# A change to a kernel

A Trainium2 kernel in raw Bass. Each change is traced through the code before it is run; then its result is given, and at the end why.

## The kernel

This version passes the check below. Parts that the changes do not touch are left out, as marked.

~~~python
import concourse.bass as bass
from concourse import mybir
from contextlib import ExitStack
def block_kernel(nc, x, w, const, out):
    F32 = mybir.dt.float32
    F32R = mybir.dt.float32r
    U32 = mybir.dt.uint32
    ALU = mybir.AluOpType
    ACT = mybir.ActivationFunctionType
    AX = mybir.AxisListType
    P = 128
    SEQS, LEN, E = x.shape
    T = LEN // P
# ... lines 14 to 16 left out
    EXPERTS, PER_BANK = 16, 4
    UNITS_B = T * EXPERTS // PER_BANK
    HEADS, D = 16, 64
    PAIRS = HEADS // 2
    INNER = HEADS * D
    BLK = 512
    BLOCKS = 3 * INNER // BLK
    HALF = D // 2
    QUAD = P // HALF
    QUADS = HEADS // QUAD
    HID_T = 512 // P
    LAYERS = 4
    CHUNKS = 4
    CHUNK = SEQS * T // CHUNKS
    LA, MOE, SA, FFN = range(LAYERS)
    ctx = ExitStack()
    with ctx:
        def sb(name, shape, dt=F32):
            return ctx.enter_context(nc.sbuf_tensor(name, shape, dt))
        def sem(name):
            return ctx.enter_context(nc.semaphore(name))
# ... lines 38 to 53 left out
        iota = sb("iota", [P, EXPERTS])
        own = sb("own", [P, EXPERTS])
# ... lines 56 to 60 left out
        centT = sb("centT", [P, EXPERTS])
        ix8 = sb("ix8", [P, T, 8], U32)
        ebias = sb("ebias", [P, EXPERTS])
# ... lines 64 to 71 left out
        wF = sb("wF", [P, (2 + 2 * HID_T) * HID_T * P])
        w1T, w2T = wF[:, 0:HID_T * P], wF[:, HID_T * P:2 * HID_T * P]
        h1T, h2T = (wF[:, (2 + k * HID_T) * HID_T * P:(2 + (k + 1) * HID_T) * HID_T * P]
# ... lines 75 to 80 left out
        first_set, second_set, third_set = ExitStack(), ExitStack(), ExitStack()
        def carver(work, size):
            top = [0]
            def carve(*shape):
                n = 1
                for s in shape:
                    n *= s
                a = work[:, top[0]:top[0] + n]
                top[0] += n
                assert top[0] <= size
                names = "abcde"[:len(shape)]
                if len(shape) > 1:
                    a = a.rearrange(f"p ({' '.join(names)}) -> p {' '.join(names)}",
                                    **{c: s for c, s in zip(names, shape)})
                return a
            return carve
        MOE_WORK, LA_WORK = 4200, 11900
        WrT = first_set.enter_context(nc.sbuf_tensor("WrT", [P, EXPERTS * E], F32))
        moe_work = first_set.enter_context(nc.sbuf_tensor("moe_work", [P, MOE_WORK], F32))
        sel = first_set.enter_context(nc.sbuf_tensor("sel", [P, EXPERTS, P], F32R))
        gT = first_set.enter_context(nc.sbuf_tensor("gT", [P, 2, LEN], F32R))
# ... lines 102 to 107 stand in the diff
                  + 3 * HEADS * T)
        MOE_END = EXPERTS * E + MOE_WORK + EXPERTS * P + 2 * LEN + 2 * E
        assert SECOND >= MOE_END + LA_WORK + 3 * INNER
        work2 = second_set.enter_context(nc.sbuf_tensor("work2", [P, SECOND], F32))
        w_hi = second_set.enter_context(nc.sbuf_tensor("w_hi", [P, 3 * INNER], F32R))
        w_lo = second_set.enter_context(nc.sbuf_tensor("w_lo", [P, 3 * INNER], F32R))
        sx_hi = second_set.enter_context(nc.sbuf_tensor("sx_hi", [P, 2, LEN], F32R))
        sx_lo = second_set.enter_context(nc.sbuf_tensor("sx_lo", [P, 2, LEN], F32R))
        second_set.close()
        THIRD = 2 * 2 * 2 * LEN + 3 * HID_T * LEN + 2 * T * E
        work3 = third_set.enter_context(nc.sbuf_tensor("work3", [P, THIRD], F32))
        def pair(name, *shape):
            return [third_set.enter_context(nc.sbuf_tensor(f"{name}_{part}", [P, *shape], F32R))
                    for part in ("hi", "lo")]
        h2S = pair("h2", HID_T, HID_T * P)
        hS, f1S = pair("fh", HID_T, LEN), pair("ff", HID_T, LEN)
        third_set.enter_context(nc.sbuf_tensor("gap", [P, SECOND - THIRD - 2 * (HID_T * HID_T * P + 2 * HID_T * LEN)],
                                               F32))
        w1S, w2S = pair("w1", HID_T * P), pair("w2", HID_T * P)
        h1S, xS = pair("h1", HID_T, HID_T * P), pair("fx", LEN)
# ... lines 128 to 133 left out
        bank = [ctx.enter_context(nc.psum_tensor(f"bank{b}", [P, BLK], F32)) for b in range(8)]
# ... lines 135 to 144 left out
        x_ready = [sem(f"x_ready{l}") for l in (LA, MOE)]
        a_qk, a_v = sem("a_qk"), sem("a_v")
        y_ready = [sem(f"y_ready{l}") for l in range(LAYERS)]
# ... lines 148 to 165 left out
        def i_is(i, *ns):
            return isinstance(i, int) and i in ns
        class Chain:
            def __init__(self, eng, s, per_step):
                self.eng, self.s, self.n = eng, s, per_step
            def begin(self, i):
                self.i, self.k = i, 0
            def mark(self, ins):
                ins.then_inc(self.s, 1)
                self.k += 1
            def need(self, back=0):
                self.eng.wait_ge(self.s, reached(self.i * self.n + self.k - back))
            def need_apart(self):
                wait_apart(self.eng, self.s, self.i * self.n + self.k, s_x[0], 16)
            def end(self):
                assert self.k == self.n, (self.k, self.n)
# ... lines 182 to 199 left out
        def norm_vector(dve, r, ch, y_of, y_count=1, fine=False):
            def stats(src):
                for t in range(T):
                    ch.mark(nc.vector.bn_stats(stat[:, t, :], src(t)))
            def aggregate(i, p):
                ch.need_apart()
# ... lines 206 to 208 left out
            def post_stats(i, p):
                dve.wait_ge(y_ready[r - 1], (i + 1) * y_count)
                stats(lambda t: y_of(p)[:, t, :])
            def post_apply(i, p):
                dve.wait_ge(n_rstd[r], i * ROUNDS[r] + 1)
                dve.wait_ge(n_x[r], reached(i))
                for t in range(T):
                    ins = nc.vector.tensor_scalar(yn[:, t, :], y_of(p)[:, t, :], mv[:, t, 0:1],
                                                  rstd[:, t:t + 1], ALU.subtract, ALU.mult)
                ins.then_inc(n_yn[r], 1)
            def pre_stats(k):
                def piece(i, p):
# ... lines 221 to 223 left out
                    else:
                        ch.need()
# ... lines 226 to 232 left out
            def pre_apply(k):
                final = k == PRE[r] - 1
                def piece(i, p):
# ... lines 236 to 238 left out
                    for t in range(T):
                        src = tile_of(X, i, t).rearrange("p a e -> p (a e)") if k == 0 else xa[:, t, :]
                        ins = nc.vector.tensor_scalar((xn if final else xa)[:, t, :], src, mv[:, t, 0:1],
                                                      rstd[:, t:t + 1], ALU.subtract, ALU.mult)
                        if not final:
                            ch.mark(ins)
# ... lines 245 to 253 left out
        def rstd_pool(pool, r, i, k):
            wait_apart(pool, n_stats[r], i * ROUNDS[r] + k + 1, s_nhalf, 1)
            nc.gpsimd.tensor_scalar(ve[:, :], mv[:, :, 1], EPS, None, ALU.add).then_inc(p_chain[r], 1)
            pool.wait_ge(p_chain[r], i * ROUNDS[r] + k + 1)
            nc.gpsimd.tensor_tensor(rstd[:, :], ve[:, :], nhalf[:, 0:T], ALU.pow).then_inc(n_rstd[r], 1)
# ... lines 259 to 262 left out
        def norm_pool(pool, r, i, k):
            rstd_pool(pool, r, i, k)
# ... lines 265 to 286 left out
        carve = carver(la_work, LA_WORK)
# ... lines 288 to 315 left out
        def la_qk_tensor(pe, i, p):
            pe.wait_ge(x_ready[LA], i + 1)
# ... lines 318 to 321 left out
        def la_v_tensor(pe, i, p):
            pe.wait_ge(x_ready[LA], i + 1)
# ... lines 324 to 328 left out
        def la_feat_vector(dve, i, p, part):
            if part == 0:
# ... lines 331 to 366 left out
        def la_mask_vector(dve, i, g, t):
            u = 2 * g + t
            tri4 = tri[:, :].rearrange("p (o l) -> p o l", o=1).to_broadcast([P, LA_PER_GROUP, P])
            dve.wait_ge(a_s, UNITS_A * i + u + 1)
            dve.wait_ge(a_nd, reached(G4 * i + g - 1))
            nc.vector.tensor_tensor(at[:, u % 4, :, :], SC[u % 4][:, :].rearrange("p (j l) -> p j l", j=LA_PER_GROUP),
                                    tri4, ALU.mult).then_inc(a_m, 1)
# ... lines 374 to 385 left out
        def la_state_vector(dve, i):
            dve.wait_ge(a_sg, i + 1)
            dve.wait_ge(a_nd, reached(G4 * i))
            nc.vector.tensor_tensor(state, STB, sm[:, :, :].rearrange("p h c -> p (h c)"), ALU.mult)\
# ... lines 390 to 406 left out
        def la_divide_vector(dve, i):
# ... lines 408 to 413 left out
            nc.vector.tensor_tensor(
                o.rearrange("p t (h c) -> p (t h) c", c=LA_D), NH[:, :, 0:LA_D],
                rden.rearrange("p (h c) -> p h c", c=1).to_broadcast([P, T * LA_HEADS, LA_D]), ALU.mult)\
# ... lines 417 to 425 left out
        def la_turn_scalar(act, i):
            act.wait_ge(a_ot, i + 1)
            act.wait_ge(y_ready[LA], reached(i))
            nc.scalar.activation(oT, TB[:, 0:LEN], ACT.Copy).then_inc(a_oT, 1)
        def la_out_tensor(pe, i):
# ... lines 431 to 434 left out
            ins.then_inc(y_ready[LA], 1)
# ... lines 436 to 453 left out
        def first_apply_vector(dve, c):
# ... lines 455 to 457 left out
            for k in range(CHUNK):
                ins = nc.vector.tensor_scalar(zxn[:, c % 2, k, :], X[:, c * CHUNK + k, :],
                                              zmv[:, c % 2, k, 0:1], zrstd[:, c % 2, k:k + 1],
                                              ALU.subtract, ALU.mult)
# ... lines 462 to 484 left out
        LA_LAG = 2
        carve = carver(moe_work, MOE_WORK)
        zr = carve(T, EXPERTS)
        t8 = carve(T, 8)
        ixf = carve(T, 2)
        nm = carve(T)
        ez = carve(T, EXPERTS)
        zs = carve(T)
# ... lines 493 to 499 stand in the diff
        XPAIRS = EXPERTS // 2
        RB, XB, YB_M = bank[1], bank[2:6], bank[6:8]
        DVE_PAIRS, FAR = 3 * XPAIRS // 4, 3
        def moe_y(p):
            return YB_M[p][:, 0:T * E].rearrange("p (t e) -> p t e", t=T)
        def pairs_done(i, k):
            return DVE_PAIRS * i + 3 * (k // 4) + k % 4 + 1
        def far_done(i, k):
# ... lines 508 to 511 left out
        y_ready[MOE] = b_main
        def moe_router_tensor(pe, i, p):
            pe.wait_ge(x_ready[MOE], i + 1)
            pe.wait_ge(b_lo, reached(i))
            for t in range(T):
                ins = nc.tensor.matmul(RB[:, t * EXPERTS:(t + 1) * EXPERTS], xT[:, p, t * P:(t + 1) * P],
                                       centT[:, :], start=True, stop=True)
            ins.then_inc(b_z, 1)
        def moe_gates_tensor(pe, i, p):
            pe.wait_ge(b_g, i + 1)
# ... lines 522 to 528 stand in the diff
                dve.wait_ge(b_z, i + 1)
                bias = ebias[:, :].rearrange("p (o e) -> p o e", o=1).to_broadcast([P, T, EXPERTS])
                dve.wait_ge(b_e, reached(i))
                ch.mark(nc.vector.tensor_tensor(zr, RB[:, 0:T * EXPERTS].rearrange("p (t e) -> p t e", t=T),
                                                bias, ALU.add))
            elif part == 1:
                ch.need_apart()
                for t in range(T):
                    ch.mark(nc.vector.max(t8[:, t, :], zr[:, t, :]))
            elif part == 2:
                ch.need_apart()
                nc.vector.tensor_scalar(nm, t8[:, :, 0], -1.0, None, ALU.mult).then_inc(b_nm, 1)
                for t in range(T):
                    ch.mark(nc.vector.max_index(ix8[:, t, :], t8[:, t, :], zr[:, t, :]))
# ... lines 543 to 565 stand in the diff
        def moe_router_scalar(act, i, p):
            act.wait_ge(b_nm, i + 1)
            act.wait_ge(b_g, reached(i))
            for t in range(T):
                nc.scalar.activation(ez[:, t, :], zr[:, t, :], ACT.Exp, bias=nm[:, t:t + 1],
                                     accum_out=zs[:, t:t + 1])
            for t in range(T):
                ins = nc.scalar.activation(e2[:, t, :], t8[:, t, 0:2], ACT.Exp, bias=nm[:, t:t + 1])
            ins.then_inc(b_e, 1)
        def moe_gates_scalar(act, i, p):
            act.wait_ge(b_gt, i + 1)
            act.wait_ge(b_gk, reached(XPAIRS * (i - 1)))
            act.wait_ge(b_sh, reached(i - 1))
            nc.scalar.activation(gT[:, p, :], RB[:, 256:256 + LEN], ACT.Copy).then_inc(b_gs, 1)
# ... lines 580 to 583 left out
        def moe_spread_tensor(pe, i, p, k):
            if k == 0:
                pe.wait_ge(b_lo, i + 1)
            if k % 4 == FAR:
                pe.wait_ge(b_ge, reached(far_done(i, k) - 1))
            else:
                pe.wait_ge(b_xg, reached(pairs_done(i, k) - 3))
            for e in range(2):
                ins = nc.tensor.matmul(XB[k % 4][:, e * LEN:(e + 1) * LEN], sel[:, 2 * k + e, :], gT[:, p, :],
                                       start=True, stop=True)
            ins.then_inc(b_gk, 1)
        def moe_scaled_vector(dve, i, k):
            dve.wait_ge(b_main, reached(XPAIRS * i + k - 3))
            wait_apart(dve, b_gk, XPAIRS * i + k + 1, s_x[0], 16)
            x2 = seq_cols(XnT, i).rearrange("p (o l) -> p o l", o=1).to_broadcast([P, 2, LEN])
            nc.vector.tensor_tensor(xg[:, k % 4, :].rearrange("p (o l) -> p o l", o=2),
                                    XB[k % 4][:, :].rearrange("p (o l) -> p o l", o=2), x2, ALU.mult)\
# ... lines 601 to 605 left out
        def moe_far_pool(pool, i, k):
            pool.wait_ge(b_main, reached(XPAIRS * i + k - 3))
            wait_apart(pool, b_ge, far_done(i, k), s_nhalf, 1)
            x2 = seq_cols(XnT, i).rearrange("p (o l) -> p o l", o=1).to_broadcast([P, 2, LEN])
            nc.gpsimd.tensor_tensor(xg[:, k % 4, :].rearrange("p (o l) -> p o l", o=2),
                                    gs.rearrange("p (o l) -> p o l", o=2), x2, ALU.mult).then_inc(b_xgp, 1)
# ... lines 612 to 619 left out
            ins.then_inc(b_sh, 1)
        def moe_pair_tensor(pe, i, p, k):
            if k % 4 == FAR:
                pe.wait_ge(b_xgp, far_done(i, k))
            else:
                pe.wait_ge(b_xg, pairs_done(i, k))
            for e in range(2):
                for t in range(T):
                    x_ = xg[:, k % 4, e * LEN + t * P:e * LEN + (t + 1) * P]
# ... lines 629 to 638 stand in the diff
        oTs = carve(2, PAIRS, LEN)
        assert MOE_END <= 3 * QUAD * T * LEN + 2 * PAIRS * LEN
        nmax = carve(HEADS, T)
        psum_ = carve(HEADS, T)
        prec = carve(HEADS, T)
        V = carve(2, T, INNER)
        QT = carve(2, QUADS, 2 * LEN)
        KT = carve(2, QUADS, 2 * LEN)
        rc = carve(2, BLK)
# ... lines 648 to 650 left out
        c_s, c_max, c_exp, c_rec, c_pn, c_pna, c_t, c_pta, c_ptv, c_v, c_oe, c_y = (
            sem(n) for n in ("c_s", "c_max", "c_exp", "c_rec", "c_pn", "c_pna", "c_t", "c_pta", "c_ptv", "c_v", "c_oe", "c_y"))
        c_whi, c_w, c_xhi, c_x = (sem(n) for n in ("c_whi", "c_w", "c_xhi", "c_x"))
# ... lines 654 to 663 left out
        def sa_weights_pool(pool, part):
            for b in range(BLOCKS):
                c = slice(b * BLK, (b + 1) * BLK)
                if part == 0:
# ... lines 668 to 689 left out
        def sa_unit_tensor(pe, i, p, a, kind, bank_):
            if a == 0 and kind == KINDS[0]:
                pe.wait_ge(c_x, i + 1)
            if kind == "v":
                t, b = a // 2, a % 2
                tokens, columns = slice(t * P, (t + 1) * P), slice(2 * INNER + b * BLK, 2 * INNER + (b + 1) * BLK)
                ins = split_product(bank_[:, :], (sx_hi[:, p, tokens], sx_lo[:, p, tokens]),
                                    (w_hi[:, columns], w_lo[:, columns]), True, True)
            else:
                for s in range(2):
                    c0 = "qk".index(kind) * INNER + (2 * a + s) * P
# ... lines 701 to 703 left out
        def sa_rope_vector(dve, i, a, kind, bank_, part):
            ru = 2 * a + "qk".index(kind)
            src = bank_[:, :].rearrange("p (s l) -> p s l", s=2)
            if part == 0:
                dve.wait_ge(c_junit, units_done(i, a, kind))
                dve.wait_ge(c_rope, reached(i * ROPES + ru - 1))
                table = rope_cos[:, :].rearrange("p (o l) -> p o l", o=1).to_broadcast([P, 2, LEN])
# ... lines 711 to 714 left out
            if kind == "q":
                ins = nc.vector.scalar_tensor_tensor(dst, src, D ** -0.5, table, ALU.mult, ALU.mult)
            else:
                ins = nc.vector.tensor_tensor(dst, src, table, ALU.mult)
            if part == 1:
# ... lines 720 to 729 left out
        def sa_scores_tensor(pe, i, p, a):
            n = i * QUADS + a
            pe.wait_ge(c_rope, ropes_done(i, a, "k"))
            pe.wait_ge(c_exp, QUAD * n)
            for t in range(T):
                for s in range(2):
                    for j in range(QUAD):
# ... lines 737 to 742 left out
        def sa_max_vector(dve, i, a, j):
            n = i * QUADS + a
            dve.wait_ge(c_s, QUAD * n + j + 1)
            nc.vector.tensor_reduce(nmax[:, QUAD * a + j, :], SB_[j][:, :].rearrange("p (t k) -> p t k", t=T),
                                    AX.X, ALU.max, negate=True).then_inc(c_max, 1)
        def sa_exp_scalar(act, i, a, j):
            n, h = i * QUADS + a, QUAD * a + j
            act.wait_ge(c_max, QUAD * n + j + 1)
            act.wait_ge(c_t, reached(QUAD * (n - 2) + j + 1))
# ... lines 752 to 755 left out
        def sa_rec_vector(dve, i, a, k):
            n, h = i * QUADS + a, QUAD * a + 2 * k
            dve.wait_ge(c_exp, QUAD * n + 2 * k + 2)
            nc.vector.reciprocal(prec[:, h:h + 2, :], psum_[:, h:h + 2, :]).then_inc(c_rec, 1)
        def sa_norm_pool(pool, i, a, j):
            n, h = i * QUADS + a, QUAD * a + j
            wait_apart(pool, c_rec, 2 * n + j // 2 + 1, s_nhalf, 1)
            parts = prec[:, h, :].rearrange("p (t o) -> p t o", o=1).to_broadcast([P, T, LEN])
            nc.gpsimd.tensor_tensor(pr[:, a % 2, j, :, :], pr[:, a % 2, j, :, :], parts, ALU.mult).then_inc(c_pn, 1)
        def sa_norm_scalar(act, i, a, j):
            n, h = i * QUADS + a, QUAD * a + j
            act.wait_ge(c_rec, 2 * n + j // 2 + 1)
            for t in range(T):
                ins = nc.scalar.activation(pr[:, a % 2, j, t, :], pr[:, a % 2, j, t, :], ACT.Copy,
                                           scale=prec[:, h, t:t + 1])
# ... lines 771 to 777 stand in the diff
                pe.wait_ge(c_pta, 2 * n + j - 1)
            for kt in range(T):
                for t in range(T):
                    ins = nc.tensor.transpose(PB[j % 2][:, kt * LEN + t * P:kt * LEN + (t + 1) * P],
                                              pr[:, a % 2, j, t, kt * P:(kt + 1) * P], ident[:, :])
            ins.then_inc(c_t, 1)
        def sa_turn_scalar(act, i, a, j):
            n = i * QUADS + a
            act.wait_ge(c_t, QUAD * n + j + 1)
# ... lines 787 to 789 left out
        def sa_turn_vector(dve, i, a, j):
            n = i * QUADS + a
            dve.wait_ge(c_t, QUAD * n + j + 1)
# ... lines 793 to 795 left out
        def sa_pv_tensor(pe, i, p, a, k):
# ... lines 797 to 802 left out
            for kt in range(T):
                for e in range(2):
                    h = QUAD * a + 2 * k + e
# ... lines 806 to 818 left out
        def sa_out_scalar(act, i, t, bank_):
# ... lines 820 to 822 left out
            nc.scalar.activation(ysb[:, t, :], bank_[:, 0:E], ACT.Copy).then_inc(y_ready[SA], 1)
# ... lines 824 to 835 left out
        carve = carver(work3, THIRD)
# ... lines 837 to 847 left out
            sem(n) for n in ("d_whi", "d_w", "d_xhi", "d_x", "d_hhi", "d_hs", "d_fhi", "d_fs"))
        ffn_weights = [(w1T, w1S[0][:, :], w1S[1][:, :]), (w2T, w2S[0][:, :], w2S[1][:, :])]
        for full, parts in ((h1T, h1S), (h2T, h2S)):
            ffn_weights += [(full[:, k, :], parts[0][:, k, :], parts[1][:, k, :]) for k in range(HID_T)]
        def ffn_weights_scalar(act, pieces):
            for k in pieces:
                nc.scalar.activation(ffn_weights[k][1], ffn_weights[k][0], ACT.Copy).then_inc(d_whi, 1)
        def ffn_weights_vector(dve, pieces):
            for k in pieces:
# ... lines 857 to 870 stand in the diff
            wait_apart(pool, d_square, i + 1, s_nhalf, 1)
            nc.gpsimd.tensor_tensor(cube[:, p, :], cube[:, p, :], part, ALU.mult).then_inc(d_cube, 1)
            wait_apart(pool, d_cube, i + 1, s_nhalf, 1)
            nc.gpsimd.tensor_tensor(cube[:, p, :], cube[:, p, :], part, ALU.subtract).then_inc(d_excess, 1)
        def ffn_excess_scalar(act, i, p):
            row = excess[:, bass.ds(i, 1)] if not isinstance(i, int) else excess[:, i:i + 1]
            act.wait_ge(d_excess, i + 1)
            nc.scalar.activation(cube[:, p, :], cube[:, p, :], ACT.Abs, accum_out=row).then_inc(d_checked, 1)
# ... lines 879 to 886 left out
        def ffn_ternary_vector(dve):
            dve.wait_ge(d_count, 1)
            nc.vector.tensor_scalar(ternary[:, :], VB[0:1, 0:1], 0.0, None, ALU.is_equal)\
# ... lines 890 to 923 left out
        def ffn_in_vector(dve, i):
            for m in range(2):
                dve.wait_ge(d_tanh, 2 * i + m + 1)
                dve.wait_ge(d_h, reached(2 * (i - 1) + m + 1))
                nc.vector.scalar_tensor_tensor(gg[:, m, :, :].rearrange("p k l -> p (k l)"),
                                               tg[:, m, :, :].rearrange("p k l -> p (k l)"), 1.0, GB[m][:, :],
                                               ALU.add, ALU.mult).then_inc(d_gg, 1)
# ... lines 931 to 933 left out
                for k in range(2):
                    ob = 2 * m + k
                    ins = nc.vector.scalar_tensor_tensor(hT[:, ob, :], UB[m][:, k * LEN:(k + 1) * LEN],
                                                         s12[:, ob:ob + 1], gg[:, m, k, :], ALU.mult, ALU.mult)
# ... lines 938 to 952 left out
        def ffn_out_tensor(pe, i):
            pe.wait_ge(d_a2, 2 * (i + 1))
            pe.wait_ge(y_ready[FFN], reached(i))
# ... lines 956 to 962 left out
        def ffn_out_vector(dve, i, p):
            dve.wait_ge(d_y, i + 1)
            nc.vector.tensor_tensor(yf[:, p, :, :], Yt,
                                    s3[:, :].rearrange("p (o e) -> p o e", o=1).to_broadcast([P, T, E]), ALU.mult)\
                .then_inc(y_ready[FFN], 1)
        block = ctx.enter_context(nc.Block())
        @block.sync
        def _(sp):
            xv = x.rearrange("b (t p) e -> p (b t) e", p=P)
            ov = out.rearrange("b (t p) e -> p (b t) e", p=P)
            for c in range(CHUNKS):
                part = slice(c * CHUNK, (c + 1) * CHUNK)
                sp.dma_start(X[:, part, :], xv[:, part, :]).then_inc(s_x[c], 16)
                if c == 0:
                    sp.dma_start(ident[:, :], const["ident"]).then_inc(s_ident, 16)
            for name, dst in (("tri", tri), ("hm", hm), ("gm", gm), ("sm", sm), ("iota", iota),
                              ("own", own), ("rope_cos", rope_cos), ("rope_sin", rope_sin)):
                sp.dma_start(dst[:], const[name]).then_inc(s_const, 16)
            sp.dma_start(la_qkv[:, :], w["L0_attn_W_qkv"]).then_inc(s_w[LA], 16)
            sp.dma_start(la_out[:, :], w["L0_attn_W_out"]).then_inc(s_w[LA], 16)
            sp.wait_ge(s_brz, 1)
            for dst, src in ((br[0:EXPERTS, :], w["L0_ffn_br"]), (br[32:32 + EXPERTS, :], w["L0_ffn_br"]),
                             (br[64:66, :], w["L0_ffn_bs"])):
                sp.dma_start(dst, src).then_inc(s_br, 16)
            for dst, src in ((centT[:, :], w["L0_ffn_centroids"]), (WrT[:, :], w["L0_ffn_Wr"]),
                             (WsT[:, :, :], w["L0_ffn_Ws"]),
                             (ebias[:, :], w["L0_ffn_expert_biases"].to_broadcast([P, EXPERTS]))):
# ... lines 990 to 994 left out
            for dst, src in ((w1T, w["L1_ffn_w1_w"]), (w2T, w["L1_ffn_w2_w"]),
# ... lines 996 to 999 left out
                             (s3[:, :], w["L1_ffn_w3_s"].to_broadcast([P, E]))):
# ... lines 1001 to 1006 left out
        def _(pool):
# ... lines 1008 to 1013 left out
            pool_xT(pool, LA, 0, 0)
            pool_xT(pool, LA, 1, 1)
            def la_step(i, p):
                if not i_is(i, 0, 1):
                    norm_pool(pool, 1, i - LA_LAG, 0)
                if i_is(i, 0):
                    pool.wait_ge(z_xnT, CHUNKS)
                if not i_is(i, SEQS - 2, SEQS - 1):
                    pool_xT(pool, LA, i + 2, p)
# ... lines 1023 to 1025 left out
                if i_is(i, 2):
                    nc.gpsimd.memset(gp.rearrange("p a t e -> p (a t e)"), 0.0).then_inc(s_gp, 1)
                    pool.wait_ge(s_gp, 1)
                    nc.gpsimd.memset(gp[:, :, :, 64:66], 0.5).then_inc(s_gp, 1)
                    pool.wait_ge(s_const, 16 * 8)
                    nc.gpsimd.tensor_copy(sel[:, :, :], own[:, :].rearrange("p (e o) -> p e o", o=1)
                                          .to_broadcast([P, EXPERTS, P])).then_inc(s_sel, 1)
                    pool.wait_ge(s_br, 16 * 3)
                    nc.gpsimd.tensor_copy(br_hi[:, :], br[:, :]).then_inc(s_brhi, 1)
                    pool.wait_ge(s_brhi, 1)
# ... lines 1036 to 1042 stand in the diff
                for k in range(ROUNDS[1]):
                    norm_pool(pool, 1, i, k)
            pool.wait_ge(n_xnT[1], SEQS)
            moe_far_pool(pool, 0, FAR)
            def moe_step(i, p):
                lag = not i_is(i, 0)
                if lag:
                    rstd_pool(pool, 2, i - 1, 0)
                if not i_is(i, SEQS - 2, SEQS - 1):
# ... lines 1052 to 1064 stand in the diff
            for a, kind in FIRST_UNITS:
                if kind == "v":
                    continue
                sa_rope_pool(pool, 0, 0, a, kind)
                if (a, kind) in SA_FIRST_ROUNDS:
                    norm_pool(pool, 2, SEQS - 1, SA_FIRST_ROUNDS.index((a, kind)))
            def sa_step(i, p):
                more = not (i_is(i, SEQS - 1))
                for a in range(QUADS):
                    two = behind(i, 2)
                    if a == 0 and two is not None:
                        rstd_pool(pool, 3, two, 0)
                    if a == 1 and two is not None:
                        residual_pool(pool, 3, two)
                    if a == 2 and two is not None:
# ... lines 1080 to 1087 stand in the diff
                        sa_rope_pool(pool, i + 1, 1 - p, a, "k")
            over_sequences(pool, sa_step, 4)
            for i in (SEQS - 2, SEQS - 1):
                for k in range(ROUNDS[3]):
                    norm_pool(pool, 3, i, k)
            def ffn_step(i, p):
                if not (i_is(i, 0)):
                    norm_pool(pool, 4, i - 1, 0)
            over_sequences(pool, ffn_step)
            norm_pool(pool, 4, SEQS - 1, 0)
        @block.vector
        def _(dve):
            chains = [Chain(dve, v_chain[r], n) for r, n in enumerate(
                (norm_marks(0), norm_marks(1), norm_marks(2), norm_marks(3), norm_marks(4)))]
            def run_piece(r, pieces, k, i, p):
                ch = chains[r]
                if k == 0:
                    ch.begin(i)
                ch.i = i
                pieces[k](i, p)
                if k == len(pieces) - 1:
                    ch.end()
# ... lines 1110 to 1116 left out
            for part in range(2):
                la_feat_vector(dve, 0, 0, part)
            n1 = norm_vector(dve, 1, chains[1], lambda p: Yt)
            def la_step(i, p):
                more, live = not i_is(i, SEQS - 1, SEQS), not i_is(i, SEQS)
                for g in range(LA_GROUPS):
# ... lines 1123 to 1128 left out
                    if g == 1 and more:
                        la_feat_vector(dve, i + 1, 1 - p, 0)
                    if not i_is(i, 0, 1):
                        run_piece(1, n1, g, i - LA_LAG, p)
                    if live:
                        la_mask_vector(dve, i, g, 1)
                    if g == 2 and more:
                        la_feat_vector(dve, i + 1, 1 - p, 1)
            over_sequences(dve, la_step, 4)
            rch = Chain(dve, b_rch, MOE_ROUTER_MARKS)
            rch.begin(0)
            dve.wait_ge(s_gp, 2)
            for part in range(MOE_EXP_PART):
                moe_router_vector(dve, rch, 0, 0, part)
            dve.wait_ge(s_w[MOE], 16 * 4)
            nc.vector.tensor_tensor(Wsh[:, :], WsT[:, 0, :], WsT[:, 1, :], ALU.add).then_inc(s_wsh, 1)
            dve.wait_ge(s_wsh, 1)
            dve.wait_ge(s_ident, 16)
            nc.vector.scalar_tensor_tensor(Wsh[:, :], Wsh[:, :], 0.5, ident[:, :], ALU.mult, ALU.add).then_inc(s_wsh, 1)
            la_step(SEQS, 0)
            for part in range(MOE_EXP_PART, MOE_ROUTER_PARTS):
                moe_router_vector(dve, rch, 0, 0, part)
            rch.end()
            for k in range(len(n1)):
                run_piece(1, n1, k, SEQS - 1, 1)
# ... lines 1154 to 1167 stand in the diff
                    if what == "low" and not i_is(i, SEQS - 1):
                        moe_low_vector(dve, i + 1, 1 - p)
                    if what == "next" and not i_is(i, SEQS - 1):
                        moe_scaled_vector(dve, i + 1, part)
            over_sequences(dve, moe_step)
            for a, kind in FIRST_UNITS:
                if kind == "v":
                    continue
                for part in range(2):
                    sa_rope_vector(dve, 0, a, kind, first_bank(a, kind), part)
# ... lines 1178 to 1183 left out
            def sa_step(i, p):
                for a in range(QUADS):
                    last = before(i, p, a)
                    more = not i_is(i, SEQS - 1)
                    for j in range(QUAD):
# ... lines 1189 to 1193 left out
                    if more:
                        sa_rope_vector(dve, i + 1, a, "q", UB_["q"], 0)
                    sa_rec_vector(dve, i, a, 1)
                    if more:
                        sa_rope_vector(dve, i + 1, a, "q", UB_["q"], 1)
                        for part in range(2):
                            sa_rope_vector(dve, i + 1, a, "k", UB_["k"], part)
                    elif a in EARLY_SLOTS:
# ... lines 1202 to 1211 left out
            nc.vector.tensor_scalar(s1h[:, :], fs[:, 0, :], 0.5, None, ALU.mult).then_inc(s_fs, 1)
            dve.wait_ge(s_fs, 1)
            nc.vector.tensor_tensor(s12[:, :], s1h[:, :], fs[:, 1, :], ALU.mult).then_inc(s_fs, 1)
# ... lines 1215 to 1225 left out
            def ffn_step(i, p):
                more, behind = not i_is(i, SEQS - 1), not i_is(i, 0)
                if more:
# ... lines 1229 to 1234 left out
                if more:
# ... lines 1236 to 1245 left out
        def _(act):
# ... lines 1247 to 1253 left out
            def la_step(i, p):
                more = not i_is(i, SEQS - 1, SEQS)
                if more:
                    la_exp_scalar(act, i + 1)
                    la_v_scalar(act, i + 1, 1 - p)
                if not i_is(i, 0):
                    la_turn_scalar(act, i - 1)
                if more:
                    la_blocks_scalar(act, i + 1, 1 - p)
                if not i_is(i, 0, 1):
# ... lines 1264 to 1269 stand in the diff
            moe_gates_scalar(act, 0, 0)
# ... lines 1271 to 1288 stand in the diff
            for a in range(QUADS):
                sa_v_scalar(act, 0, 0, a, first_bank(a, "v"))
            norm_scalar(act, 2, SEQS - 1)
            def sa_step(i, p):
                for a in range(QUADS):
# ... lines 1294 to 1305 stand in the diff
                        sa_pv_scalar(act, *last)
                    if not i_is(i, SEQS - 1):
                        sa_v_scalar(act, i + 1, 1 - p, a, UB_["v"])
                    elif a in EARLY_SLOTS:
                        if a == 0:
                            act.wait_ge(s_w[FFN], 16 * 7)
                            act.wait_ge(c_junit, SEQS * UNITS_S)
                        ffn_weights_scalar(act, EARLY_SLOTS[a])
            over_sequences(act, sa_step, 4)
# ... lines 1315 to 1340 left out
        def _(pe):
# ... lines 1342 to 1345 left out
            pe.wait_ge(s_w[LA], 32)
# ... lines 1347 to 1349 left out
            def la_step(i, p):
                more, live = not i_is(i, SEQS - 1, SEQS), not i_is(i, SEQS)
                for g in range(LA_GROUPS):
# ... lines 1353 to 1363 left out
                    if g == 0 and more:
                        la_qk_tensor(pe, i + 1, 1 - p)
                    if g == 1 and more:
# ... lines 1367 to 1369 left out
                if more:
                    la_ktok_tensor(pe, i + 1, 1 - p)
                if not i_is(i, 0, 1):
                    pe.wait_ge(a_oT, reached(i - 1))
                    norm_tensor(pe, 1, i - LA_LAG, TB)
# ... lines 1375 to 1377 left out
            moe_router_tensor(pe, 0, 0)
            la_step(SEQS, 0)
            moe_gates_tensor(pe, 0, 0)
            norm_tensor(pe, 1, SEQS - 1, TB)
            pe.wait_ge(n_xnT[1], SEQS)
            pe.wait_ge(a_m, UNITS_A * SEQS)
            pe.wait_ge(a_o, SEQS)
            pe.wait_ge(n_yn[1], SEQS)
            pe.wait_ge(s_wsh, 2)
            pe.wait_ge(s_sel, 1)
# ... lines 1388 to 1409 stand in the diff
            for a, kind in FIRST_UNITS:
                sa_first_wait(pe, a, kind)
                for p in range(2):
                    if first_bank(a, kind) is YB_M[p]:
                        pe.wait_ge(n_yn[2], SEQS - 1 + p)
                sa_unit_tensor(pe, 0, 0, a, kind, first_bank(a, kind))
            norm_tensor(pe, 2, SEQS - 1)
            pe.wait_ge(c_jv, ROPES)
            pe.wait_ge(c_js, VS)
            pe.wait_ge(n_xnT[2], SEQS)
            def sa_step(i, p):
                for a in range(QUADS):
                    n = i * QUADS + a
                    last = before(i, p, a)
                    more = not i_is(i, SEQS - 1)
                    pe.wait_ge(c_jv, ROPES * (i + 1) + 2 * a if more else ROPES * SEQS)
# ... lines 1426 to 1429 left out
                    if more:
                        pe.wait_ge(c_js, VS * (i + 1) + a)
                        sa_unit_tensor(pe, i + 1, 1 - p, a, "v", UB_["v"])
                    if more:
                        pe.wait_ge(c_exp, QUAD * n + 1)
                        sa_unit_tensor(pe, i + 1, 1 - p, a, "q", UB_["q"])
                        pe.wait_ge(c_exp, QUAD * n + 2)
# ... lines 1437 to 1440 left out
                    if a in SA_Y_SLOTS and not i_is(i, 0):
                        pe.wait_ge(c_exp, QUAD * n + 3)
                        sa_out_tensor(pe, i - 1, 1 - p, SA_Y_SLOTS.index(a), YB)
                    if a == SA_NT_SLOT and behind(i, 2) is not None:
                        pe.wait_ge(c_exp, QUAD * n + 3)
# ... lines 1446 to 1448 left out
                    if a in SA_Y_SLOTS and not i_is(i, 0):
                        pe.wait_ge(y_ready[SA], T * (i - 1) + SA_Y_SLOTS.index(a) + 1)
# ... lines 1451 to 1457 left out
            pe.wait_ge(c_exp, QUAD * QUADS * SEQS)
# ... lines 1459 to 1464 left out
            pe.wait_ge(y_ready[SA], T * SEQS)
# ... lines 1466 to 1491 left out
_WEIGHTS = {
# ... lines 1493 to 1496 left out
    "L0_ffn_Wr": lambda a: a.transpose(2, 0, 1).reshape(a.shape[2], -1),
# ... lines 1498 to 1516 left out
def _constants(np):
# ... lines 1518 to 1526 left out
    c["iota"] = np.broadcast_to(np.arange(16, dtype=f)[None], (128, 16))
# ... lines 1528 to 1535 left out
def kernel(**inputs):
# ... lines 1537 to 1542 left out
    def given(name, a):
        a = np.ascontiguousarray(a)
        arrays[f"in_{name}"] = a
        return nc.dram_tensor(f"in_{name}", a.shape, mb.dt.from_np(a.dtype), kind="ExternalInput").ap()
# ... lines 1547 to 1551 left out
    shape = inputs["L0_attn_x"].shape
    out = nc.dram_tensor("out_0", shape, mb.dt.float32, kind="ExternalOutput").ap()
# ... lines 1554 to 1556 left out
~~~

## The check

Each version is built for the chip and then run in the instruction-level simulator with its race detector on. The run must end, and the outputs must be finite and agree with the reference within bounds. A version can fail by a data race, a semaphore race, a deadlock, NaN or inf, wrong values, a read of memory that it has not written, or a refusal by the build. The simulator fills memory that was never written with NaN and refuses most reads of bytes that still belong to an earlier tile.

## Change 1, to the kernel above

~~~diff
--- before.py
+++ after.py
@@ -102,6 +102,8 @@
         br_hi = first_set.enter_context(nc.sbuf_tensor("br_hi", [P, E], F32R))
         br_lo = first_set.enter_context(nc.sbuf_tensor("br_lo", [P, E], F32R))
         la_work = first_set.enter_context(nc.sbuf_tensor("la_work", [P, LA_WORK], F32))
+        CHECK = wF.shape[1] // SEQS
+        cube = first_set.enter_context(nc.sbuf_tensor("cube", [P, 2, CHECK], F32))
         w_qkv = first_set.enter_context(nc.sbuf_tensor("w_qkv", [P, 3 * INNER], F32))
         first_set.close()
         SECOND = (2 * (2 * PAIRS * LEN + T * INNER) + 3 * QUAD * T * LEN + 2 * PAIRS * LEN + 4 * BLK
@@ -493,7 +495,7 @@
         e2 = carve(T, 2)
         rz = carve(T)
         g2 = carve(T, 2)
-        oh = carve(2, T, EXPERTS)
+        oh = carve(T, 2, EXPERTS)
         gp = carve(2, T, P)
         xg = carve(4, 2 * LEN)
         gs = carve(2 * LEN)
@@ -522,7 +524,7 @@
             for t in range(T):
                 ins = nc.tensor.transpose(RB[:, 256 + t * P:256 + (t + 1) * P], gp[:, p, t, :], ident[:, :])
             ins.then_inc(b_gt, 1)
-        MOE_ROUTER_MARKS, MOE_ROUTER_PARTS = 13, 8
+        MOE_ROUTER_MARKS, MOE_ROUTER_PARTS = 10, 8
         MOE_EXP_PART = 4
         def moe_router_vector(dve, ch, i, p, part):
             if part == 0:
@@ -543,23 +545,25 @@
             elif part == 3:
                 ch.need()
                 ch.mark(nc.vector.tensor_copy(ixf, ix8[:, :, 0:2]))
+                ch.need()
+                every = iota[:, :].rearrange("p (t k e) -> p t k e", t=1, k=1).to_broadcast([P, T, 2, EXPERTS])
+                ch.mark(nc.vector.tensor_tensor(
+                    oh, every, ixf.rearrange("p t (k e) -> p t k e", e=1).to_broadcast([P, T, 2, EXPERTS]), ALU.is_equal))
             elif part == 4:
                 dve.wait_ge(b_e, i + 1)
                 ch.mark(nc.vector.reciprocal(rz, zs))
             elif part == 5:
                 ch.need()
-                for t in range(T):
-                    ch.mark(nc.vector.tensor_scalar(g2[:, t, :], e2[:, t, :], rz[:, t:t + 1], None, ALU.mult))
+                ch.mark(nc.vector.tensor_tensor(g2, e2, rz.rearrange("p (t k) -> p t k", k=1).to_broadcast([P, T, 2]),
+                                                ALU.mult))
             elif part == 6:
                 ch.need()
-                for t in range(T):
-                    for k in range(2):
-                        ch.mark(nc.vector.tensor_scalar(oh[:, k, t, :], iota[:, :], ixf[:, t, k:k + 1],
-                                                        g2[:, t, k:k + 1], ALU.is_equal, ALU.mult))
+                ch.mark(nc.vector.tensor_tensor(
+                    oh, oh, g2.rearrange("p t (k e) -> p t k e", e=1).to_broadcast([P, T, 2, EXPERTS]), ALU.mult))
             else:
                 ch.need()
                 dve.wait_ge(b_gt, reached(i - 1))
-                one, two = (oh[:, k, :, :].rearrange("p t (o e) -> p t o e", o=1).to_broadcast([P, T, 2, EXPERTS])
+                one, two = (oh[:, :, k, :].rearrange("p t (o e) -> p t o e", o=1).to_broadcast([P, T, 2, EXPERTS])
                             for k in range(2))
                 nc.vector.tensor_tensor(gp[:, p, :, 0:64].rearrange("p t (o e) -> p t o e", o=2)[:, :, :, 0:EXPERTS],
                                         one, two, ALU.add).then_inc(b_g, 1)
@@ -629,10 +633,10 @@
                     ins = nc.tensor.matmul(moe_y(p)[:, t, :], x_, WrT[:, (2 * k + e) * E:(2 * k + e + 1) * E],
                                            start=False, stop=(k == XPAIRS - 1 and e == 1 and t == T - 1))
             ins.then_inc(b_main, 1)
-        MOE_ORDER = (("norm", 0), ("norm", 1), ("pair", 4), ("router", 0), ("pair", 5), ("router", 1), ("norm", 2),
-                     ("pair", 6), ("router", 2), ("router", 3), ("norm", 3), ("norm", 4), ("router", 4), ("router", 5),
-                     ("router", 6), ("router", 7), ("norm", 5), ("norm", 6), ("norm", 7), ("low", 0), ("next", 0),
-                     ("norm", 8), ("next", 1), ("next", 2))
+        MOE_ORDER = (("norm", 0), ("norm", 1), ("pair", 4), ("late", 4), ("late", 5), ("late", 6), ("late", 7), ("pair", 5),
+                     ("norm", 2), ("pair", 6), ("norm", 3), ("norm", 4), ("low", 0), ("norm", 5), ("next", 0),
+                     ("early", 0), ("norm", 6), ("norm", 7), ("early", 1), ("next", 1), ("early", 2), ("norm", 8),
+                     ("early", 3), ("next", 2))
         carve = carver(work2, SECOND)
         pr = carve(2, QUAD, T, LEN)
         pT = carve(QUAD, T, LEN)
@@ -771,7 +775,7 @@
             ins.then_inc(c_pna, 1)
         def sa_turn_tensor(pe, i, a, j):
             n = i * QUADS + a
-            pe.wait_ge(c_pn if j < 2 else c_pna, 2 * n + j % 2 + 1)
+            pe.wait_ge(c_pn if j == 0 else c_pna, n + 1 if j == 0 else (QUAD - 1) * n + j)
             if j < 2:
                 pe.wait_ge(c_ptv, reached(2 * (n - 1) + j + 1))
             else:
@@ -857,14 +861,11 @@
                 full, hi, lo = ffn_weights[k]
                 dve.wait_ge(d_whi, k + 1)
                 nc.vector.tensor_tensor(lo, full, hi, ALU.subtract).then_inc(d_w, 1)
-        CHECK = wF.shape[1] // SEQS
-        cube = work2[:, MOE_END:MOE_END + 2 * CHECK].rearrange("p (a c) -> p a c", a=2)
         d_square, d_cube, d_excess, d_checked, d_row, d_count, d_ternary = (
             sem(n) for n in ("d_square", "d_cube", "d_excess", "d_checked", "d_row", "d_count", "d_ternary"))
         def ffn_excess_pool(pool, i, p):
             if i_is(i, 0):
                 pool.wait_ge(s_w[FFN], 16 * 7)
-                pool.wait_ge(y_ready[LA], SEQS)
             part = wF[:, bass.ds(i * CHECK, CHECK)] if not isinstance(i, int) else wF[:, i * CHECK:(i + 1) * CHECK]
             wait_apart(pool, d_checked, reached(i - 1), s_nhalf, 1)
             nc.gpsimd.tensor_tensor(cube[:, p, :], part, part, ALU.mult).then_inc(d_square, 1)
@@ -1036,7 +1037,10 @@
                     nc.gpsimd.tensor_tensor(br_lo[:, :], br[:, :], br_hi[:, :], ALU.subtract).then_inc(s_brlo, 1)
                 if not i_is(i, 0, 1):
                     norm_pool(pool, 1, i - LA_LAG, 1)
+                    ffn_excess_pool(pool, i - LA_LAG, p)
             over_sequences(pool, la_step, 4)
+            for i in range(SEQS - LA_LAG, SEQS):
+                ffn_excess_pool(pool, i, i % 2)
             pool_xT(pool, MOE, 0, 0)
             pool_xT(pool, MOE, 1, 1)
             for i in range(SEQS - LA_LAG, SEQS):
@@ -1052,13 +1056,12 @@
                     pool_xT(pool, MOE, i + 2, p)
                 if lag:
                     residual_pool(pool, 2, i - 1)
+                    rstd_pool(pool, 2, i - 1, 1)
                 moe_far_pool(pool, i, 4 + FAR)
                 if lag:
-                    rstd_pool(pool, 2, i - 1, 1)
                     rstd_pool(pool, 2, i - 1, 2)
                 if not i_is(i, SEQS - 1):
                     moe_far_pool(pool, i + 1, FAR)
-                ffn_excess_pool(pool, i, p)
             over_sequences(pool, moe_step)
             sa_input_pool(pool, 0, 0)
             sa_input_pool(pool, 1, 1)
@@ -1080,8 +1083,7 @@
                         rstd_pool(pool, 3, two, 1)
                     if a == SA_INPUT_SLOT and not i_is(i, SEQS - 2, SEQS - 1):
                         sa_input_pool(pool, i + 2, p)
-                    for j in range(2):
-                        sa_norm_pool(pool, i, a, j)
+                    sa_norm_pool(pool, i, a, 0)
                     if more:
                         sa_rope_pool(pool, i + 1, 1 - p, a, "q")
                     if more:
@@ -1154,14 +1156,21 @@
             moe_low_vector(dve, 0, 0)
             for k in range(FAR):
                 moe_scaled_vector(dve, 0, k)
+            rch.begin(1)
+            for part in range(MOE_EXP_PART):
+                moe_router_vector(dve, rch, 1, 1, part)
             n2 = norm_vector(dve, 2, chains[2], moe_y, XPAIRS, fine=True)
             def moe_step(i, p):
                 for what, part in MOE_ORDER:
                     if what == "norm" and not i_is(i, 0):
                         run_piece(2, n2, part, i - 1, 1 - p)
-                    if what == "router" and not i_is(i, SEQS - 1):
+                    if what == "early" and not i_is(i, SEQS - 2, SEQS - 1):
                         if part == 0:
-                            rch.begin(i + 1)
+                            rch.begin(i + 2)
+                        rch.i = i + 2
+                        moe_router_vector(dve, rch, i + 2, p, part)
+                    if what == "late" and not i_is(i, SEQS - 1):
+                        rch.i = i + 1
                         moe_router_vector(dve, rch, i + 1, 1 - p, part)
                     if what == "pair":
                         moe_scaled_vector(dve, i, part)
@@ -1264,6 +1273,8 @@
                     norm_scalar(act, 1, i - LA_LAG, TB[:, 0:LEN])
                 if more:
                     la_ktok_scalar(act, i + 1)
+                if not i_is(i, 0, 1, 2):
+                    ffn_excess_scalar(act, i - LA_LAG - 1, 1 - p)
             over_sequences(act, la_step, 4)
             moe_router_scalar(act, 0, 0)
             la_step(SEQS, 0)
@@ -1271,18 +1282,20 @@
             norm_scalar(act, 1, SEQS - 1, TB[:, 0:LEN])
             act.wait_ge(s_w[SA], 16 * 4)
             moe_far_scalar(act, 0, FAR)
+            moe_router_scalar(act, 1, 1)
+            for i in range(SEQS - 2, SEQS):
+                ffn_excess_scalar(act, i, i % 2)
             def moe_step(i, p):
                 more = not i_is(i, SEQS - 1, SEQS)
-                if not i_is(i, 0):
-                    ffn_excess_scalar(act, i - 1, 1 - p)
                 if not i_is(i, 0, 1):
                     norm_scalar(act, 2, i - 2)
                 if more:
-                    moe_router_scalar(act, i + 1, 1 - p)
+                    moe_gates_scalar(act, i + 1, 1 - p)
                 if not i_is(i, SEQS):
                     moe_far_scalar(act, i, 4 + FAR)
+                if not i_is(i, SEQS - 2, SEQS - 1, SEQS):
+                    moe_router_scalar(act, i + 2, p)
                 if more:
-                    moe_gates_scalar(act, i + 1, 1 - p)
                     moe_far_scalar(act, i + 1, FAR)
             over_sequences(act, moe_step, 4)
             moe_step(SEQS, 0)
@@ -1294,12 +1307,12 @@
                     last = before(i, p, a)
                     for j in range(QUAD):
                         sa_exp_scalar(act, i, a, j)
+                    for j in range(1, 4):
+                        sa_norm_scalar(act, i, a, j)
                     if a in SA_Y_SLOTS and not i_is(i, 0):
                         sa_out_scalar(act, i - 1, SA_Y_SLOTS.index(a), YB)
                     if a == SA_NT_SLOT and behind(i, 2) is not None:
                         norm_scalar(act, 3, i - 2, YB[:, 0:LEN])
-                    for j in range(2, 4):
-                        sa_norm_scalar(act, i, a, j)
                     for j in range(2):
                         sa_turn_scalar(act, i, a, j)
                     if last:
@@ -1388,22 +1401,22 @@
             pe.wait_ge(s_brlo, 1)
             for k in range(4):
                 moe_spread_tensor(pe, 0, 0, k)
+            moe_router_tensor(pe, 1, 1)
             def moe_step(i, p):
                 more = not i_is(i, SEQS - 1)
-                if more:
-                    moe_router_tensor(pe, i + 1, 1 - p)
                 moe_shared_tensor(pe, i, p)
                 for k in range(XPAIRS):
                     moe_pair_tensor(pe, i, p, k)
                     if k < 4:
                         moe_spread_tensor(pe, i, p, k + 4)
+                    elif more:
+                        moe_spread_tensor(pe, i + 1, 1 - p, k - 4)
                     if k == 0 and not i_is(i, 0, 1):
                         norm_tensor(pe, 2, i - 2)
-                    if k == 5 and more:
+                    if k == 2 and more:
                         moe_gates_tensor(pe, i + 1, 1 - p)
-                    if k >= 6 and more:
-                        for k2 in range(2):
-                            moe_spread_tensor(pe, i + 1, 1 - p, 2 * (k - 6) + k2)
+                    if k == 4 and not i_is(i, SEQS - 2, SEQS - 1):
+                        moe_router_tensor(pe, i + 2, p)
             over_sequences(pe, moe_step, 4)
             norm_tensor(pe, 2, SEQS - 2)
             pe.wait_ge(c_w, BLOCKS)
~~~

### Trace

1. Hunks in order.
 - SBUF: `cube` [P, 2, CHECK] becomes a tensor of `first_set`, between `la_work` and `w_qkv`.
 - `oh` goes from (2, T, 16) to (T, 2, 16).
 - Router marks go from 13 to 10; parts 3, 5 and 6 use broadcast `tensor_tensor`; part 7 indexes `oh[:, :, k, :]`.
 - `MOE_ORDER`: router pieces split into "late" (i+1) and "early" (i+2).
 - `sa_turn_tensor`: new counts on `c_pn`, `c_pna`.
 - `ffn_excess_pool`: wait on `y_ready[LA]` removed, old `cube` removed.
 - Pool: `ffn_excess_pool` moves from the MoE steps to the LA steps plus a two-trip loop; one `rstd_pool` moves; one `sa_norm_pool` per slot remains.
 - Vector: the router for sequence 1 is begun before the loop.
 - Scalar: `ffn_excess_scalar` moves into `la_step` and after it; MoE order changes; softmax norms cover j = 1..3.
 - Tensor: the router runs two ahead; gates and spreads move.

2. Shapes. `XB` viewed as (2, l) against [P, 2, LEN] gives 2·LEN = 512, so LEN = 256 and T = 2. E = 128 follows from `Wsh` being added to `ident`. `wF` has (2 + 8)·4·128 = 5120 columns, so CHECK = 5120 / SEQS.

3. Router marks. Part 0: 1; part 1: 2; part 2: 2; part 3: 1 + 1; part 4: 1; part 5: 1; part 6: 1. The sum is 10, equal to the constant. Does splitting parts across steps upset the chain? Parts 0–3 leave k = 7. "late" sets only `rch.i = i + 1` and takes k to 10. "early" 0 then calls `rch.begin(i + 2)`, and it comes after "late" 7 in `MOE_ORDER`. For i = 0, late serves sequence 1, begun by `rch.begin(1)`; for i = SEQS-2, late serves SEQS-1 and early is skipped. The chain closes.

4. New router operands. `ixf` is T×2 viewed (T, 2, 1) and broadcast to (T, 2, 16), matching `oh`; `rz` becomes (T, 1) broadcast to (T, 2); `g2` likewise. All are SBUF operands on VectorE. `is_equal` writes `oh` before part 6 reads it, with `ch.need()` between (parts 4 and 5 intervene). Part 7 takes k on the new third axis. The same numbers result.

5. Softmax counts. Pool now does only j = 0, one `c_pn` per n: `n + 1` fits. Scalar does j = 1, 2, 3: by the end of head j of slot n, `c_pna` is 3n + j, which is `(QUAD - 1) * n + j`. At n = 0, j = 1 the wait is 1; at n = 5, j = 3 it is 18. These agree.

6. `cube` space. MOE_END = 2048 + 4200 + 2048 + 512 + 256 = 9064. With 11900 and 3072 the sum is 24036, and SECOND = 12288 + 6144 + 4096 + 2048 + 96 = 24672, leaving 636 words. The unchanged assert omits `cube`, which adds 2·CHECK. For SEQS = 16 that is 640, so the end of `w_qkv` would lie under `w_hi`. SEQS is not printed; X and XnT of 32 sequences (32 KiB each) plus second set (127360 bytes) plus `wF` (20480) make 213376 bytes, above the 208 KiB the Trainium skill gives as usable, if XnT is full size. An overlap is thus likely. Whether it bites depends on `sa_weights_pool`, mostly left out. It stays open and would be met only once those weights are split.

7. Excess pipeline, first trips. Pool in LA step i = 2 runs excess 0 with p = 0, waiting `d_checked` for `reached(-1)`. From its uses, such as `reached(i - 1)` at i = 0, `reached(n)` is n floored at zero. Scalar at i = 3 runs index `i - LA_LAG - 1` = 0 with slot `1 - p` = 0: matching. Pool excess 2 (i = 4) waits `d_checked` ≥ 1, given by Scalar in step 3. A middle trip, i = 8: Pool excess 6 waits ≥ 5, and Scalar's step 7 handles index 4, the fifth. The steady state runs.

8. Excess pipeline, end. Scalar's loop ends with `la_step(SEQS-1)`, which runs index SEQS-4, so `d_checked` = SEQS-3. Its queue then holds `moe_router_scalar(act, 0, 0)` and only after that `la_step(SEQS, 0)`, whose new tail runs index SEQS-3.
 Pool's loop ends with excess SEQS-3. The new code follows:
 `for i in range(SEQS - LA_LAG, SEQS): ffn_excess_pool(pool, i, i % 2)`
 and only then `pool_xT(pool, MOE, 0, 0)`.
 Trip i = SEQS-2 waits `reached(SEQS-3)` = SEQS-3: met. Trip i = SEQS-1 waits `reached(SEQS-2)` = SEQS-2: this needs Scalar's index SEQS-3.

9. Can Scalar reach index SEQS-3 while Pool waits? `moe_router_scalar` begins `act.wait_ge(b_nm, i + 1)`, so `b_nm` ≥ 1. `b_nm` is raised in Vector's part 2, behind part 0's `dve.wait_ge(b_z, i + 1)`. `b_z` is raised by `moe_router_tensor(pe, 0, 0)`, which begins `pe.wait_ge(x_ready[MOE], i + 1)`. The MoE input is made by `pool_xT(pool, MOE, 0, 0)`; its body is left out, but it is the only printed maker of that input, as `pool_xT(pool, LA, ...)` is for `la_qk_tensor`. That call lies behind the waiting Pool excess.

 The cycle is: Pool excess SEQS-1 → `d_checked` → Scalar `la_step(SEQS, 0)` → behind `moe_router_scalar(0)` → `b_nm` → Vector → `b_z` → Tensor → `x_ready[MOE]` → Pool `pool_xT`, behind the excess. The Trainium skill states that each engine has its own instruction stream and synchronizes only through semaphores, so a wait early in a stream holds what follows. With SEQS = 16 the numbers are: Pool waits for 14, and the count stands at 13 for ever.

10. Could another increment lift `d_checked`? The only printed one is in `ffn_excess_scalar`, and the two-trip loop on Scalar (SEQS-2, SEQS-1) comes later still. Could two `cube` slots make the wait lighter? No: `reached(i - 1)` already allows one unchecked predecessor, and two, SEQS-3 and SEQS-2, are unchecked here. The cycle stands.

11. Remaining places. Tensor's `moe_gates_tensor(i+1)` at k = 2 needs `b_g` from late 7, which follows pair 4 in Vector's order; pair 4 needs spread 4, issued at k = 0. That closes. Removing the `y_ready[LA]` wait fits the move, since `cube` no longer lies under `la_work`.

12. Weighing. The circular wait comes at the end of LA, before any MoE step, and holds on every schedule, since it rests on stream order and exact counts. The possible overlap of `w_qkv` with `w_hi` comes later and depends on unseen lines. The forecast is a deadlock, with Pool stuck on `d_checked`.

Verdict before the run: it deadlocks (chance of passing: 4 in 100).

### Result

The version failed with a data race.

~~~text
RaceCondition: Single-core race (core 0)
READ(w_qkv) without proper synchronization with prior op WRITE(w_hi) which is Pool instruction #19, but this READ is only synchronized with Pool instructions through #16.
Prior Instruction I-142 :  PL TensorCopy wait:S[s_w2]>=64 out=[dt.float32r@w_hi_set:[[3072, 128], [1, 512]]] in=[dt.float32@w_qkv_set:[[3072, 128], [1, 512]]]  update:S[c_whi]++1
Current Instruction I-147 :  PL TensorCopy out=[dt.float32r@w_hi_set+2560:[[3072, 128], [1, 512]]] in=[dt.float32@w_qkv_set+2560:[[3072, 128], [1, 512]]]  update:S[c_whi]++1
~~~

## Trying a fix

Step 6 found this overlap: the current read, `w_qkv` +2560 (I-147), is its sixth block, whose end reaches the start of `w_hi`, written by I-142. With SEQS likely 16, the sum of the sizes passes SECOND by 640 - 636 = 4 words. Steps 8 and 9's deadlock needs mending too.

~~~diff
--- before.py
+++ after.py
@@ -95,5 +95,5 @@
                 return a
             return carve
-        MOE_WORK, LA_WORK = 4200, 11900
+        MOE_WORK, LA_WORK = 4136, 11900
         WrT = first_set.enter_context(nc.sbuf_tensor("WrT", [P, EXPERTS * E], F32))
         moe_work = first_set.enter_context(nc.sbuf_tensor("moe_work", [P, MOE_WORK], F32))
@@ -110,5 +110,5 @@
                   + 3 * HEADS * T)
         MOE_END = EXPERTS * E + MOE_WORK + EXPERTS * P + 2 * LEN + 2 * E
-        assert SECOND >= MOE_END + LA_WORK + 3 * INNER
+        assert SECOND >= MOE_END + LA_WORK + 2 * CHECK + 3 * INNER
         work2 = second_set.enter_context(nc.sbuf_tensor("work2", [P, SECOND], F32))
         w_hi = second_set.enter_context(nc.sbuf_tensor("w_hi", [P, 3 * INNER], F32R))
@@ -1040,6 +1040,4 @@
                     ffn_excess_pool(pool, i - LA_LAG, p)
             over_sequences(pool, la_step, 4)
-            for i in range(SEQS - LA_LAG, SEQS):
-                ffn_excess_pool(pool, i, i % 2)
             pool_xT(pool, MOE, 0, 0)
             pool_xT(pool, MOE, 1, 1)
@@ -1047,4 +1045,6 @@
                 for k in range(ROUNDS[1]):
                     norm_pool(pool, 1, i, k)
+            for i in range(SEQS - LA_LAG, SEQS):
+                ffn_excess_pool(pool, i, i % 2)
             pool.wait_ge(n_xnT[1], SEQS)
             moe_far_pool(pool, 0, FAR)
~~~

The printed `moe_work` carves need 3234 words, so 4136 suffices; at SEQS 16 the sizes up to the end of `w_qkv` sum to 24612, below 24672, and the assert now counts `cube`. The last two Pool excess calls follow `pool_xT` and the norms of SEQS-2 and SEQS-1, which Scalar's `la_step(SEQS, 0)` likely needs through Vector and Tensor, so that cycle opens. Unprinted carves, and races in the reordered router or softmax that the early stop hid, remain the risk. Chance of passing: 72 in 100.

The patched version passed the check.

The pass confirms that the moved end of `w_qkv` clears `w_hi`, and the widened assert, holding, caps 2·CHECK at 700. The patch cures the overlap by trimming 64 spare words, with no added wait. It was not run on a chip. The reordered Pool calls were not tested alone and rest partly on left-out bodies.

## Why change 1 failed

The deciding rule comes from the message: a read must be synchronized with a prior write of the same bytes. Before the change no such bytes existed: `w_qkv` ended inside `work2`, and the unwidened assert counted every tensor below it.

A chip would be harmed too: each Q7 core meets its own rows in order, so the last block is read after its tail was overwritten. A wait would leave it wrong (not run).

The trace in hindsight. Step 6 left the overlap "open", and step 12 then said it "comes later" than the circular wait, assuming without a check that the weights are split after LA.

Printed code points the other way. Pool's lines from `over_sequences(pool, la_step, 4)` through `moe_step` to `sa_input_pool(pool, 0, 0)` contain no call of `sa_weights_pool`, while Tensor needs `pe.wait_ge(c_w, BLOCKS)` before the first SA units. The Pool copies into `w_hi` are therefore very likely issued no later than `la_step`, ahead of the two-trip excess loop.

The circular wait of steps 8 and 9 was not run to: the race stopped the run first. It rests on `pool_xT` raising `x_ready[MOE]`, whose body is not printed, so it is likely but not shown. The patched version lacks it, because its last edit puts the two excess trips after `pool_xT(pool, MOE, ...)` and the norms.

To carry over. When a buffer is inserted ahead of others in an overlaid set, add its words to the unchanged space assert and see what lies past the end. Before ranking the overlap after another fault, find where in its engine's stream the overlapping write can be issued.
